# A change to a kernel

A Trainium2 kernel in raw Bass. Each change is traced through the code before it is run; then its result is given, and at the end why.

## The inputs

From the reference program:

~~~python
kernel_name = 'mk_conv_seq_d2_conv_nchw64_r4_22c021'
~~~

The reference program's inputs, by name, type and shape:

~~~text
x: float32 [8, 16, 64, 64]
L0_conv_ln_w: float32 [16]
L0_conv_ln_b: float32 [16]
L0_conv_dw_w: float32 [16, 1, 3, 3]
L0_conv_dw_b: float32 [16]
L0_conv_eca_w1: float32 [1, 1, 3]
L0_conv_eca_w2: float32 [1, 1, 3]
L0_conv_eca_w3: float32 [1, 1, 3]
L0_conv_eca_wc: float32 [1, 3, 3]
L0_conv_wq: float32 [16, 16]
L0_conv_wk: float32 [16, 16]
L0_conv_wv: float32 [16, 16]
L0_conv_down_w: float32 [8, 1, 2, 2]
L0_conv_down_b: float32 [8]
L0_conv_sa_w: float32 [1, 16]
L0_conv_sa_b: float32 [1]
L0_conv_po_w: float32 [16, 16]
L0_conv_po_b: float32 [16]
L1_conv_w_off: float32 [27, 16, 3, 3]
L1_conv_b_off: float32 [27]
L1_conv_w: float32 [16, 16, 3, 3]
L1_conv_b: float32 [16]
L1_conv_gamma: float32 [16]
L1_conv_beta: float32 [16]
~~~

## The kernel

This version passes the check below. Parts that the changes do not touch are left out, as marked.

~~~python
from contextlib import ExitStack
import numpy as np
import concourse.bass as bass
from concourse import mybir
F32 = mybir.dt.float32
ALU = mybir.AluOpType
ACT = mybir.ActivationFunctionType
AX = mybir.AxisListType
B, C, H, W = 8, 16, 64, 64
HW = H * W
P = B * C
WS = 8
NWR = H // WS
CS = C // 2
# ... lines 15 to 17 left out
K1 = WS * WS
K2 = (WS // 2) ** 2
CH = 512
NCH = HW // CH
RPC = CH // W
KK = 9
OC = 3 * KK
PAIRS = B // 2
BR = 4
NR = 2 * BR + 1
TOP = BR + 1
NBLK = -(-H // NR)
# ... lines 30 to 35 left out
THIRD = KK // 3 * NR
KEEP = THIRD + 3
ROUNDS = (3, 3, 2)
UB = 3
XS = (H + 2) * (W + 2)
_WCOLS = [("wq", C), ("wk", C), ("wv", C), ("po", C), ("sa", 1), ("woff", KK * OC), ("w", KK * C),
# ... lines 42 to 48 stand in the diff
    at, out = 0, {}
    for name, n in spec:
        out[name] = (at, at + n)
        at += n
    return out, at
WCOL, NWC = _columns(_WCOLS)
RCOL, NRC = _columns(_RCOLS)
CCOL, NCC = _columns(_CCOLS)
def constants():
    c = np.zeros((P, NCC), np.float32)
    def put(name, a):
        c[:a.shape[0], CCOL[name][0]:CCOL[name][1]] = a.reshape(a.shape[0], -1)
    p = np.arange(P)
    bm = (p[:, None] // C == np.arange(B)).astype(np.float32)
# ... lines 63 to 69 stand in the diff
    put("osum", (p[:, None] % C == p[None] % C).astype(np.float32))
    put("wide", np.concatenate([np.zeros((P, P - B)), bm / C, np.zeros((P, P - B))], axis=1))
    put("spread", (p[:, None, None] // B % 4 == np.arange(4)[None, :, None]) * (p[:, None, None] % B == p[None, None] // C))
    put("negx", -(p[:, None] % W).astype(np.float32))
    place = np.concatenate([[W * (g // 2) + OC * (g % 2) + k for k in range(OC)] for g in range(PAIRS)])
    ch = np.full(P, -1)
    ch[place] = np.arange(PAIRS * OC) % OC
    isx = (ch >= KK) & (ch < 2 * KK)
    put("kxadd", (isx * (ch % 3 - 1.0))[:, None].astype(np.float32))
    put("xg", isx[:, None] * (np.arange(CH) % W)[None].astype(np.float32))
    put("pick", (p[:, None] == place[None]).astype(np.float32))
    put("jrel", np.tile(np.arange(NR) - float(BR), (P, 1)))
    put("jabs", np.tile(np.arange(NBLK * NR) * 1.0, (P, 1)))
    y, k = np.meshgrid(np.arange(H), np.arange(KK), indexing="ij")
    put("yabs", (y - y % 2 + k // 3 - 1.0).reshape(1, -1) + (p // W)[:, None])
    put("eps_ln", np.full((P, 1), LN_EPS))
    put("eps_bn", np.full((P, 1), BN_EPS))
    return c, np.zeros((1, 1), np.float32)
def build(nc, x, wpack, rpack, boff, consts, selc, out):
    ctx = ExitStack()
    with ctx:
        def sb(name, shape, dt=F32):
            return ctx.enter_context(nc.sbuf_tensor(name, shape, dt))
        def sem(name):
            return ctx.enter_context(nc.semaphore(name))
# ... lines 95 to 110 left out
        def cutter(name, n):
            region, at = sb(name, [P, n]), [0]
            def cut(k):
                if k is None:
                    at[0] = 0
                    return None
                at[0] += k
                assert at[0] <= n, (name, at[0], n)
                return region[:, at[0] - k:at[0]]
# ... lines 120 to 122 left out
        qw = cut(HW)
        kw = cut(HW)
        vw = cut(HW)
        kv = cut(NWR * NWR * 2 * K2)
# ... lines 127 to 132 left out
        sxf = cut(KK * 2 * CH // 2)
        cut(8)
        z = sxf[:, 0:HW]
        px = sxf.rearrange("p (r a) -> p r a", r=PXR)
        aw = cut(H * KK * NR)
        img = cut(IR * KK * C)
# ... lines 139 to 152 stand in the diff
        xs_soon = cut2(PAIRS // 2 * XS)
        cut2(None)
        wt = cut2(2 * 2 * KK * W).rearrange("p (u q k s) -> p u q k s", u=2, q=2, k=KK)
        uu = cut2(UB * 2 * NA * C).rearrange("p (u o a) -> p u o a", u=2 * UB, o=C)
        band_rows = uu[:, 2].rearrange("p o a -> p (o a)").rearrange("p (k a) -> p k a", k=KK)
        def xs_of(g):
            return (xs_soon, xs_late)[g // 2][:, g % 2 * XS:(g % 2 + 1) * XS]
        py = x0t[:, 0:H * PAIRS * KK]
        x0 = x0t[:, :]
        PS = ctx.enter_context(nc.psum_tensor("PS", [P, 8, 512], F32))
# ... lines 163 to 166 left out
        def c_(name, parts=P):
            return cst[0:parts, CCOL[name][0]:CCOL[name][1]]
        def grid(flat, c):
            return flat.rearrange("p (r c) -> p r c", c=c)
        ident = c_("ident")
# ... lines 172 to 178 left out
        tap1 = two[:, 0, 0:WS * (W - 1)].rearrange("p (r c) -> p r c", c=W - 1)
        kv4 = kv.rearrange("p (w t k) -> p w t k", t=2, k=K2)
        def mid(ap, n):
            return ap.unsqueeze(1).to_broadcast([ap.shape[0], n, ap.shape[1]])
        def end(ap, n):
            return ap.unsqueeze(len(ap.shape)).to_broadcast(list(ap.shape) + [n])
        def done(n, per=1):
            return (n + 3) * per
        def free(n, per=1):
            return (n + 1) * per
        x_in, w_in, b_in = sem("x_in"), sem("w_in"), sem("b_in")
        bd_ready, pads_ready = sem("bd_ready"), sem("pads_ready")
        mu_ready, xc_ready, sq_ready, var_ready = sem("mu_ready"), sem("xc_ready"), sem("sq_ready"), sem("var_ready")
        std_ready, rstd_ready, xn_ready, ln_ready = sem("std_ready"), sem("rstd_ready"), sem("xn_ready"), sem("ln_ready")
        ext_ready = sem("ext_ready")
        rest_in, rb_ready = sem("rest_in"), sem("rb_ready")
        woff_zero = sem("woff_zero")
        qkv_ready, q_out, k_out, v_out = sem("qkv_ready"), sem("q_out"), sem("k_out"), sem("v_out")
        lead_step, lead_ready = sem("lead_step"), sem("lead_ready")
# ... lines 198 to 204 stand in the diff
        yc_ready, gate_ready, sg_ready, gx_ready = sem("yc_ready"), sem("gate_ready"), sem("sg_ready"), sem("gx_ready")
        y_used, po_ready, xl_ready = sem("y_used"), sem("po_ready"), sem("xl_ready")
        om_ready, om_out, tr_ready, py_out, mk_out = sem("om_ready"), sem("om_out"), sem("tr_ready"), sem("py_out"), sem("mk_out")
        slot_ready = sem("slot_ready")
        xs_in = [sem("xs_in%d" % j) for j in range(4)]
# ... lines 210 to 214 left out
        act_turn = sem("act_turn")
# ... lines 216 to 257 left out
        def _(sp):
# ... lines 259 to 288 left out
            def pass_px(p, g, band):
# ... lines 290 to 294 left out
                with sp.Fori(0, NCH - 1) as c:
# ... lines 296 to 299 left out
            with sp.Fori(0, 4) as n:
# ... lines 301 to 305 left out
        def _(pool):
            pool.memset(v0, 0.0).then_inc(pads_ready, 1)
            pool.memset(v1, 0.0).then_inc(pads_ready, 1)
            pool.wait_ge(pads_ready, 2)
            for h in range(2):
                pool.memset(v0[64 * h:64 * (h + 1), :, :, :, h, CS:CS + 1].rearrange("p u w a c -> p (u w a) c"), 1.0).then_inc(pads_ready, 1)
            pool.wait_ge(pads_ready, 4)
            pool.wait_ge(w_in, 48)
            pool.tensor_copy(v1.rearrange("p u w (b c) -> p (u w) b c", b=B)[:, :, :, 0:1],
                             c_("bmask").unsqueeze(1).unsqueeze(3).to_broadcast([P, 4, B, 1])).then_inc(pads_ready, 1)
            pool.memset(xp[:, :], 0.0).then_inc(pads_ready, 1)
            pool.tensor_tensor(wg[:, :, :], mid(w_("w"), PAIRS), end(c_("bmod"), KK * C), ALU.mult).then_inc(wg_ready, 1)
            pool.wait_ge(ln_ready, done(NCH - 1))
# ... lines 319 to 325 stand in the diff
            def four(i):
                for jj in range(4):
                    n, u = 4 * i + jj, jj % 2
# ... lines 329 to 342 stand in the diff
                pool.sem_inc(pool_turn, 1)
                rows = x13[:, bass.ds(WS * i + WS, WS), 1:W]
                pool.tensor_tensor(rows, rows, tap1, ALU.add).then_inc(lead_ready, 1)
            four(NWR - 1)
            pool.wait_ge(ye_out, done(31))
# ... lines 348 to 350 left out
            pool.sem_inc(gx_ready, 2)
            with pool.Fori(0, NCH // 2) as step:
                for u in range(2):
                    n = 2 * step + u
                    pool.wait_ge(sg_ready, done(n))
                    pool.sem_inc(pool_turn, 1)
                    pool.tensor_tensor(two[:, u, CH:], two[:, u, CH:], x1[:, bass.ds(n * CH, CH)], ALU.mult).then_inc(gx_ready, 1)
# ... lines 358 to 360 left out
            pool.sem_inc(ad_ready, 2)
            pool.sem_inc(aw_ready, 2)
            pool.sem_inc(fold_ready, 2)
            def stage(g, yc, u, h):
                pool.tensor_tensor(
                    two[:, u, :].rearrange("p (r h c) -> p r h c", h=2, c=W)[:, :, h, :],
                    xp3[:, bass.ds(RPC * yc + 1, RPC), 1:1 + W],
                    c_("bmask")[:, bass.ds(g + h * PAIRS, 1)].unsqueeze(2).to_broadcast([P, RPC, W]),
                    ALU.mult).then_inc(is_ready, 1)
            def difference(g, yc, rows_of_band):
                rows = bass.ds(RPC * yc, RPC)
                pool.tensor_tensor(
                    aw4[:, rows],
                    py4[:, rows, bass.ds(g, 1), :].rearrange("p r g k -> p (r g) k").unsqueeze(3).to_broadcast([P, RPC, KK, NR]),
                    mid(rows_of_band, RPC).unsqueeze(2).to_broadcast([P, RPC, KK, NR]), ALU.subtract).then_inc(ad_ready, 1)
            def modulate(n, g, yc):
                rows = bass.ds(RPC * yc, RPC)
                pool.wait_ge(ar_ready, done(n))
                pool.sem_inc(pool_turn, 1)
                pool.tensor_tensor(
                    aw4[:, rows], aw4[:, rows],
                    mk4[:, rows, bass.ds(g, 1), :].rearrange("p r g k -> p (r g) k").unsqueeze(3).to_broadcast([P, RPC, KK, NR]),
                    ALU.mult).then_inc(aw_ready, 1)
# ... lines 384 to 420 left out
        def _(dve):
# ... lines 422 to 430 left out
            bm = c_("bmask")
            v.tensor_scalar(bd[:, MEAN, :].rearrange("p (b c) -> p b c", b=B), end(bm, C), 1.0 / C, None, ALU.mult).then_inc(bd_ready, 1)
            def deviations(n, u):
                rows = bass.ds(n * RPC, RPC)
                dve.wait_ge(mu_ready, done(n))
                v.tensor_tensor(xe3[:, rows, 0:W], x03[:, rows, :], grid(PS[:, u, :], W), ALU.subtract).then_inc(xc_ready, 1)
            def normalise(n, u):
                rows = bass.ds(n * RPC, RPC)
                dve.wait_ge(rb_ready, done(n))
                v.tensor_tensor(xe3[:, rows, 0:W], xe3[:, rows, 0:W], grid(PS[:, u, :], W), ALU.mult).then_inc(xn_ready, 1)
# ... lines 441 to 443 left out
            for slot, name in ((WQ, "wq"), (WK, "wk"), (WV, "wv"), (PO, "po")):
                v.tensor_tensor(bd[:, slot, :].rearrange("p (b c) -> p b c", b=B), mid(w_(name), B), end(bm, C), ALU.mult).then_inc(bd_ready, 1)
            v.tensor_scalar(bd[:, SA, :].rearrange("p (b c) -> p b c", b=B), end(bm, C), w_("sa"), None, ALU.mult).then_inc(bd_ready, 1)
            dve.wait_ge(woff_zero, 2)
            for kx in range(3):
                part, e = slice(32 * kx, 32 * (kx + 1)), 2 * (kx % 2)
                v.tensor_tensor(
                    woff[part, :, 0:2 * OC].rearrange("p t (b k) -> p t b k", b=2),
                    w_("woff")[part].rearrange("p (t x k) -> p t x k", t=3, k=OC)[:, :, kx, :].unsqueeze(2).to_broadcast([32, 3, 2, OC]),
                    mid(c_("bmod")[part, e:e + 2], 3).unsqueeze(3).to_broadcast([32, 3, 2, OC]), ALU.mult).then_inc(bd_ready, 1)
            dve.wait_ge(b_in, 32)
            v.tensor_scalar(bcol[:, :], bcol[:, :], c_("kxadd"), None, ALU.add).then_inc(bd_ready, 1)
# ... lines 456 to 458 left out
            dve.wait_ge(sq_ready, done(NCH - 1))
            with dve.Fori(0, NCH // 2) as step:
                for u in range(2):
                    normalise(2 * step + u, u)
            def halve(n):
                dve.wait_ge(v_out, done(n))
                dve.wait_ge(k_out, done(n))
                for tap in range(4):
                    for t, src in enumerate((kw, vw)):
                        o = kv4[:, bass.ds(NWR * n, NWR), t, :].rearrange("p w (r s) -> p w r s", r=4)
                        s4 = src[:, bass.ds(n * CH, CH)].rearrange("p (w r a s b) -> p a b w r s", r=4, a=2, s=4, b=2)[:, tap // 2, tap % 2]
                        if tap == 0:
                            ins = v.tensor_scalar(o, s4, w_("down")[:, 0:1], w_("down_b") if t == 0 else 0.0, ALU.mult, ALU.add)
                        else:
                            dve.wait_ge(down_step, 8 * n + 2 * tap - 1 + t)
                            ins = v.scalar_tensor_tensor(o, s4, w_("down")[:, tap:tap + 1], o, ALU.mult, ALU.add)
                        ins.then_inc(down_step, 1)
            with dve.Fori(0, NCH) as n:
# ... lines 477 to 502 stand in the diff
                first, last = (isinstance(i, int) and i == e for e in (0, NWR - 1))
                before = 0 if first else (KK - 2) * i
                for t in which:
                    dy, dx = taps[t]
                    wcol = w_("dw")[:, 3 * (dy + 1) + dx + 1:3 * (dy + 1) + dx + 2]
                    above, below = int(first and dy < 0), int(last and dy > 0)
                    ca, cb = max(0, -dx), W - max(0, dx)
                    src = xe3[:, bass.ds(WS * i + above + dy, WS - above - below), ca + dx:cb + dx]
                    dst = x13[:, bass.ds(WS * i + above, WS - above - below), ca:cb]
                    if t == 0:
                        ins = v.tensor_scalar(dst, src, wcol, w_("dw_b"), ALU.mult, ALU.add)
                    else:
# ... lines 515 to 518 left out
                        ins = v.scalar_tensor_tensor(dst, src, wcol, dst, ALU.mult, ALU.add)
                    ins.then_inc(conv_step, 1)
            def four_steps(i, parts):
                for jj, which in enumerate(parts):
                    n = 4 * i + jj
                    started = not (isinstance(n, int) and n == 0)
                    scores(n, jj % 2)
# ... lines 526 to 538 left out
            dve.wait_ge(conv_step, (KK - 2) * NWR + 2)
            v.reduce_sum(small[:, 48 + NWR:49 + NWR], x1[:, (H - WS) * W:], axis=AX.X).then_inc(eca_step, 1)
            dve.wait_ge(eca_step, 1)
            dve.wait_ge(x1_sum, NWR - 1)
            v.reduce_sum(small[:, 0:1], small[:, 49:49 + NWR], axis=AX.X).then_inc(eca_step, 1)
            dve.wait_ge(eca_step, 2)
            v.tensor_scalar(small[:, 16:32], c_("ec"), small[:, 0:1], None, ALU.mult).then_inc(eca_step, 1)
# ... lines 546 to 549 left out
            for t in range(3):
                for j, d in enumerate((1, 2, 4)):
# ... lines 552 to 554 left out
                    if t == 0:
                        ins = v.tensor_scalar(zz, src, wc, None, ALU.mult)
                    else:
                        dve.wait_ge(eca_step, steps - 2)
                        ins = v.scalar_tensor_tensor(zz, src, wc, zz, ALU.mult, ALU.add)
                    ins.then_inc(eca_step, 1)
                    steps += 1
            for j in range(3):
                for t in range(3):
# ... lines 564 to 567 left out
                    if j == t == 0:
                        ins = v.tensor_scalar(acc, src, wc, None, ALU.mult)
                    else:
                        ins = v.scalar_tensor_tensor(acc, src, wc, acc, ALU.mult, ALU.add)
# ... lines 572 to 576 left out
            v.tensor_tensor(small[:, 32:48], PS[:, 6, 32:48], c_("ec"), ALU.mult).then_inc(eca_step, 1)
# ... lines 578 to 639 left out
            def interpolate(p, g, band):
                dve.wait_ge(aw_ready, p * NCH + NCH + LAST + 1)
                dve.sem_inc(dve_turn, 1)
                with dve.Fori(0, STEPS) as step:
# ... lines 644 to 647 left out
                    part = small[:, 16:48].rearrange("p (y o) -> p y o", y=2)
# ... lines 649 to 653 left out
            with dve.If(large == 0):
                interpolate_all()
                dve.wait_ge(os_ready, done(PAIRS * STEPS - 1))
                dve.sem_inc(ob_ready, 1)
            with dve.Else():
# ... lines 659 to 667 left out
                dve.sem_inc(ob_ready, 1)
            with dve.Fori(0, NCH) as n:
                dve.wait_ge(z_ready, done(n))
                dve.sem_inc(dve_turn, 1)
# ... lines 672 to 675 left out
            v.tensor_scalar(small[:, 4:5], PS[:, 6, 0:1], -1.0 / B, None, ALU.mult).then_inc(bn_step, 1)
# ... lines 677 to 679 left out
            v.scalar_tensor_tensor(small[:, 9:10], small[:, 5:6], small[:, 5:6], small[:, 3:4], ALU.mult, ALU.add).then_inc(bn_sq, 1)
# ... lines 681 to 683 left out
            v.tensor_tensor(small[:, 6:7], small[:, 6:7], w_("gamma"), ALU.mult).then_inc(bn_step, 1)
            dve.wait_ge(bn_step, 4)
            v.scalar_tensor_tensor(small[:, 7:8], small[:, 4:5], small[:, 6:7], w_("beta"), ALU.mult, ALU.add).then_inc(bn_aff, 1)
            with dve.Fori(0, 4) as n:
                dve.wait_ge(f_ready, n + 1)
                zc = z[:, bass.ds(n * 1024, 1024)]
                v.tensor_tensor(grid(zc, W), grid(zc, W), xp3[:, bass.ds(n * 16 + 1, 16), 1:1 + W], ALU.add).then_inc(r_ready, 1)
        @block.scalar
        def _(act):
            a = nc.scalar
            act.dma_start(wr[:, :], wpack).then_inc(w_in, 16)
            act.dma_start(rp[:, :], rpack.to_broadcast([P, NRC])).then_inc(w_in, 16)
# ... lines 696 to 702 stand in the diff
                act.wait_ge(xc_ready, done(n))
                act.wait_ge(var_ready, free(n))
                act.sem_inc(act_turn, 1)
                a.activation(grid(two[:, u, 0:CH], W), xe3[:, bass.ds(n * RPC, RPC), 0:W], ACT.Square).then_inc(sq_ready, 1)
            def affine(n):
                rows = xe3[:, bass.ds(n * RPC, RPC), 0:W]
                act.wait_ge(xn_ready, done(n))
                act.sem_inc(act_turn, 1)
                a.activation(rows, rows, ACT.Identity, bias=w_("ln_b"), scale=w_("ln_w")).then_inc(ln_ready, 1)
# ... lines 712 to 714 left out
            with act.Fori(1, NCH // 2) as step:
# ... lines 716 to 718 left out
            a.activation(rs, PS[:, 2, 0:HW // C], ACT.Sqrt, bias=c_("eps_ln")).then_inc(std_ready, 1)
            with act.Fori(0, NCH) as n:
                affine(n)
            with act.Fori(0, NCH // 2) as step:
                i = step * 2
                for u in range(2):
                    n = i + u
                    act.wait_ge(qkv_ready, done(n))
                    for dst, bank, s in ((kw, 2 + u, k_out), (vw, 4 + u, v_out), (qw, u, q_out)):
                        a.activation(dst[:, bass.ds(n * CH, CH)].rearrange("p (j r c) -> p r j c", j=NWR, r=WS),
                                     PS[:, bank, :].rearrange("p (r j c) -> p r j c", j=NWR, r=WS), ACT.Copy).then_inc(s, 1)
            def values(n, u):
                act.wait_ge(vt_ready, done(n))
# ... lines 732 to 740 stand in the diff
                a.activation(ee[:, u, :], ee[:, u, :], ACT.Exp, scale=SCALE).then_inc(exp_ready, 1)
            def probs(n, u):
                act.wait_ge(pt_ready, done(n))
                act.wait_ge(o_ready, free(n))
                a.activation(pts[:, u, 0:4, :].rearrange("p t k -> p (t k)"), PS[:, 6, :], ACT.Copy).then_inc(pt_out, 1)
                a.activation(pts[:, u, 4, :], PS[:, 7, 0:P], ACT.Copy).then_inc(pt_out, 1)
            def write(n, row, col):
# ... lines 748 to 765 stand in the diff
                    act.sem_inc(act_turn, 1)
                a.activation(x13[:, bass.ds(WS * i, WS), :], xe3[:, bass.ds(WS * i, WS), 0:W], ACT.Identity,
                             bias=w_("dw_b"), scale=w_("dw")[:, 4:5]).then_inc(lead_step, 1)
                a.activation(tap1, xe3[:, bass.ds(WS * i - 1, WS), 0:W - 1], ACT.Copy, scale=w_("dw")[:, 0:1]).then_inc(lead_step, 1)
            def row_sum(i):
                act.wait_ge(conv_step, (KK - 2) * (i + 1) + 2)
                act.sem_inc(act_turn, 1)
                rows = x1[:, bass.ds(i * CH, CH)]
                a.activation(rows, rows, ACT.Copy, accum_out=small[:, bass.ds(i + 49, 1)]).then_inc(x1_sum, 1)
            for n in range(4):
# ... lines 776 to 783 stand in the diff
                if n >= 2:
                    write(n - 2, SHIFT, 16 * (n - 2) + SHIFT)
            def four(i, last):
                for jj in range(4):
# ... lines 788 to 795 stand in the diff
                    if jj == 0 and not last:
                        lead(i + 1)
                    write(n - 2, WS * i + SHIFT - (WS if jj < 2 else 0), 16 * ((jj - 2) % 4) + SHIFT)
            with act.Fori(1, NWR - 1) as i:
                four(i, False)
            four(NWR - 1, True)
            probs(31, 1)
            write(30, WS * (NWR - 1) + SHIFT, 32 + SHIFT)
            write(31, WS * (NWR - 1) + SHIFT, 48 + SHIFT)
            act.wait_ge(eca_pre, 1)
            a.activation(ecab[:, 108:108 + C], ecab[:, 92:92 + C], ACT.Sigmoid).then_inc(eca_gate, 1)
            with act.Fori(0, NCH // 2) as step:
                i = step * 2
                for u in range(2):
                    n = i + u
                    act.wait_ge(gate_ready, done(n))
                    act.wait_ge(po_ready, free(n))
                    a.activation(two[:, u, CH:], PS[:, u, :], ACT.Sigmoid, bias=r_("sa_b")).then_inc(sg_ready, 1)
            def hats(n, i, loads):
                rows = px[:, GR * i:GR * (i + 1), :].rearrange("p q a -> p (q a)")
                act.wait_ge(px_in[i], 32 * loads)
                act.sem_inc(act_turn, 1)
                a.activation(rows, rows, ACT.Abs, bias=c_("negx")).then_inc(ab_ready, 1)
# ... lines 819 to 821 left out
            def slots_out(q, slot, b, bank):
                act.wait_ge(slot_ready, done(q))
                act.sem_inc(act_turn, 1)
                a.activation(img4[:, :, bass.ds(slot, ROUNDS[b]), :].rearrange("p k r o -> p r k o"),
                             PS[:, bank, 0:KK * C * ROUNDS[b]].rearrange("p (r k o) -> p r k o", k=KK, o=C), ACT.Copy).then_inc(row_out, 1)
            def image_chunk(n, yc, u):
                act.wait_ge(im_ready, done(n))
                act.sem_inc(act_turn, 1)
                for b, k in enumerate((3, 3, 2)):
                    a.activation(img4[:, :, bass.ds(RPC * yc + TOP + 3 * b, k), :].rearrange("p k r o -> p r k o"),
                                 PS[:, 4 * u + b, 0:144 * k].rearrange("p (r k o) -> p r k o", k=KK, o=C),
                                 ACT.Copy).then_inc(im_out, 1)
# ... lines 834 to 851 left out
            def weights_ahead():
                def pair(g, last, chunks):
                    def chunk(c, u):
                        s = g * NCH + c
                        first, end = (isinstance(c, int) and c == e for e in (0, NCH - 1))
# ... lines 857 to 921 left out
        def _(pe):
            def mm(o, l, r, start=True, stop=True):
                return nc.tensor.matmul(o, l, r, start=start, stop=stop)
            for s, n in ((rb_ready, 2), (mu_ready, 2), (var_ready, 2), (qkv_ready, 2), (s_ready, 2), (vt_ready, 2), (pt_ready, 2), (o_ready, 2),
                         (ot_ready, 2), (gate_ready, 2), (y_used, 2), (po_ready, 2), (om_ready, 4), (tr_ready, 2), (im_ready, 2), (slot_ready, 2),
                         (t_ready, 4), (ot2_ready, 2)):
                pe.sem_inc(s, n)
            pe.wait_ge(x_in, 16)
            pe.wait_ge(bd_ready, 1)
            def means(n, u):
                pe.wait_ge(xc_ready, free(n))
                mm(PS[:, u, :], bd[:, MEAN, :], x0[:, bass.ds(n * CH, CH)]).then_inc(mu_ready, 1)
            def variances(n, u):
                pe.wait_ge(sq_ready, done(n))
                for q in (2 * n, 2 * n + 1):
                    at = CCOL["wide"][0] + P - B - B * q
                    ins = mm(PS[:, 2, 0:HW // C], cst[:, at:at + P], two[:, u, HW // C * (q % 2):HW // C * (q % 2 + 1)],
                             start=q == 0, stop=q == C - 1)
                ins.then_inc(var_ready, 1)
# ... lines 941 to 948 left out
            for n in range(NCH):
                pe.wait_ge(xc_ready, done(min(n, 1) + NCH - 2))
                pe.wait_ge(xn_ready, free(n))
                for q in (2 * n, 2 * n + 1):
                    part, at = slice(32 * (q // 4), 32 * (q // 4 + 1)), CCOL["spread"][0] + P * (q % 4)
                    ins = mm(PS[:, n % 2, HW // C * (q % 2):HW // C * (q % 2 + 1)], cst[part, at:at + P], rs[part, :])
                ins.then_inc(rb_ready, 1)
            pe.wait_ge(bd_ready, 11)
            pe.wait_ge(ext_ready, 2)
            with pe.Fori(0, NCH // 2) as step:
                i = step * 2
                for u in range(2):
                    n = i + u
                    pe.wait_ge(q_out, free(n))
                    pe.wait_ge(k_out, free(n))
                    pe.wait_ge(v_out, free(n))
                    src = xe3[:, bass.ds(n * WS + SHIFT, WS), SHIFT:SHIFT + W]
                    mm(PS[:, u, :], bd[:, WQ, :], src)
# ... lines 967 to 988 stand in the diff
            def attend(n, u):
                pe.wait_ge(pt_out, done(n, 2))
                pe.wait_ge(vt_out, done(n, 3))
                pe.wait_ge(on_ready, 2 * n + 4)
# ... lines 993 to 1007 stand in the diff
                values(n, n % 2)
                if n >= 2:
# ... lines 1010 to 1023 stand in the diff
            back(31, 1)
            pe.wait_ge(pt_out, done(31, 2))
            pe.wait_ge(eca_step, 3)
            mm(PS[0:B, 6, 0:C], c_("bmask"), small[:, 16:32]).then_inc(eca_sum, 1)
            pe.wait_ge(eca_gate, 1)
            pe.wait_ge(eca_step, 4)
            pe.wait_ge(pt_out, done(31, 2))
            mm(PS[:, 6, 32:48], cst[0:B, CCOL["bmt"][0]:CCOL["bmt"][1]], ecab[:, 108:108 + C]).then_inc(eca_back, 1)
            def gate(n):
                u = n % 2
                pe.wait_ge(yc_ready, done(n))
                pe.wait_ge(sg_ready, free(n))
                mm(PS[:, u, :], bd[:, SA, :], two[:, u, 0:CH]).then_inc(gate_ready, 1)
                if n >= 4:
                    pe.wait_ge(xl_ready, done(n - 4))
                mm(PS[:, 2 + n % 4, :], bd[:, PO, :], two[:, u, 0:CH], stop=False).then_inc(y_used, 1)
            gate(0)
            gate(1)
            for n in range(NCH):
                pe.wait_ge(gx_ready, done(n))
                mm(PS[:, 2 + n % 4, :], bd[:, PO, :], two[:, n % 2, CH:], start=False).then_inc(po_ready, 1)
# ... lines 1045 to 1047 left out
            def offsets(n, u):
                pe.wait_ge(om_out, free(n, 2))
                for h in range(2):
                    for ky in range(3):
                        for side in range(2):
                            ins = mm(PS[W * side:W * (side + 1), 2 * h + u, :], woff[0:96, ky, :],
                                     grid(xs_of(2 * h + side), W + 2)[0:96, n * RPC + ky:n * RPC + ky + RPC, 0:W], start=ky == 0, stop=ky == 2)
                    ins.then_inc(om_ready, 1)
            def image_rows(g, y, bank, b):
                for r in range(ROUNDS[b]):
                    for h in range(2):
                        part = slice(W * h, W * (h + 1))
                        ins = mm(PS[part, bank, KK * C * r:KK * C * (r + 1)], xp3[part, y + 3 * b + r + 1, 1:1 + W], wg[part, g, :])
# ... lines 1061 to 1066 left out
            def to_samples(n, u):
# ... lines 1068 to 1070 left out
                for r in range(RPC):
                    for h in range(2):
                        q, line = r % 2, 2 * (r // 2) + h
                        ins = mm(PS[64 * q:64 * (q + 1), 4 + line // 4, (line % 4) * PAIRS * OC:(line % 4 + 1) * PAIRS * OC],
# ... lines 1075 to 1087 left out
            def image_chunk(n, u):
                pe.wait_ge(is_ready, done(n, 2))
                pe.wait_ge(im_out, free(n, 3))
                for r in range(RPC):
                    ins = image_row(4 * u + r // 3, 144 * (r % 3), u, r)
# ... lines 1093 to 1096 left out
            def taps(n, u, rows_of):
                pe.wait_ge(wt_ready, done(n))
                for t in range(3):
                    pe.wait_ge(u_ready, 3 * n + t + 1)
                    pe.sem_inc(pe_turn, 1)
                    for k in range(3 * t, 3 * t + 3):
                        for h, q in ((0, 0), (1, 1), (0, 1), (1, 0)):
                            image, row = slice(W * h, W * (h + 1)), slice(W * q, W * (q + 1))
                            ins = mm(PS[row, 2 * t + h, 144 * (k % 3):144 * (k % 3 + 1)], wt[image, u, q, k, :], rows_of(k, q)[image])
# ... lines 1106 to 1113 left out
            def sample_all():
                def pair(g):
# ... lines 1116 to 1139 left out
            for n in range(NCH):
                pe.wait_ge(z_ready, free(n))
                for r in range(SPC):
                    for h in range(2):
                        line = RPC * n + 2 * r + h
                        ins = mm(PS[64 * h:64 * (h + 1), n % 2, P * r:P * (r + 1)], osam[:, PAIRS * C * line:PAIRS * C * (line + 1)], ident)
# ... lines 1146 to 1150 left out
def kernel(**inputs):
# ... lines 1152 to 1167 left out
    arrays = {
        "x": a["x"],
        "wpack": np.tile(np.concatenate([parts[n] for n, _ in _WCOLS], axis=1), (B, 1)),
        "rpack": np.concatenate([rows[n].reshape(1, -1) for n, _ in _RCOLS], axis=1),
        "boff": np.tile(a[L1 + "b_off"][:, None], (PAIRS, 1)),
# ... lines 1173 to 1180 left out
~~~

## The check

Each version is built for the chip and then run in the instruction-level simulator with its race detector on. The run must end, and the outputs must be finite and agree with the reference within bounds. A version can fail by a data race, a semaphore race, a deadlock, NaN or inf, wrong values, a read of memory that it has not written, or a refusal by the build. The simulator fills memory that was never written with NaN and refuses most reads of bytes that still belong to an earlier tile.

## Change 1, to the kernel above

~~~diff
--- before.py
+++ after.py
@@ -42,7 +42,7 @@
           ("ln_w", 1), ("ln_b", 1), ("dw_b", 1), ("po_b", 1), ("dw", KK), ("down", 4), ("down_b", 1),
           ("b", 1), ("gamma", 1), ("beta", 1)]
 _RCOLS = [("w1", 3), ("w2", 3), ("w3", 3), ("wc", 9), ("sa_b", 1)]
-_CCOLS = [("ident", P), ("eps_ln", 1), ("eps_bn", 1), ("bmask", B), ("bmod", PAIRS), ("h0", B), ("h1", B), ("ec", C), ("wide", 2 * P - B), ("spread", 4 * P), ("bmt", P), ("osum", P),
+_CCOLS = [("ident", P), ("eps_ln", 1), ("eps_bn", 1), ("bmask", B), ("bmod", PAIRS), ("e0", 2), ("e1", 2), ("h1", B), ("ec", C), ("wide", 2 * P - B), ("spread", 4 * P), ("bmt", P), ("osum", P),
           ("negx", 1), ("kxadd", 1), ("xg", CH), ("pick", PAIRS * OC), ("jrel", NR),
           ("jabs", NBLK * NR), ("yabs", H * KK)]
 def _columns(spec):
@@ -63,7 +63,9 @@
     put("ident", np.eye(P, dtype=np.float32))
     put("bmask", bm)
     put("bmod", bm[:, :PAIRS] + bm[:, PAIRS:])
-    put("h0", bm * (p[:, None] % C < CS))
+    pair = (p[:, None] // C % 2 == np.arange(2)).astype(np.float32)
+    put("e0", pair * (p[:, None] % C < CS))
+    put("e1", pair * (p[:, None] % C >= CS))
     put("h1", bm * (p[:, None] % C >= CS))
     put("ec", (p[:, None] % C == np.arange(C)).astype(np.float32))
     put("bmt", bm.T)
@@ -139,14 +141,12 @@
         bns = aw[:, 0:6 * NCH]
         mk = cut(H * PAIRS * KK)
         cut2 = cutter("region2", 2 * 2 * KK * W + UB * 2 * NA * C)
-        kb = cut2(2 * 2 * B * K1).rearrange("p (u w k) -> p u w k", u=2, w=2)
-        kvb = cut2(2 * 2 * 2 * B * K2).rearrange("p (u w t k) -> p u w t k", u=2, w=2, t=2)
+        kb = cut2(2 * 2 * 2 * (K1 + K2)).rearrange("p (u w k) -> p u w k", u=2, w=2)
+        vb = cut2(2 * 2 * B * K2).rearrange("p (u w k) -> p u w k", u=2, w=2)
         ee = cut2(2 * B * (K1 + K2)).rearrange("p (u k) -> p u k", u=2)
         pts = cut2(2 * 5 * P).rearrange("p (u t k) -> p u t k", u=2, t=5)
         v0 = cut2(2 * 2 * P).rearrange("p (u w a b c) -> p u w a b c", u=2, w=2, a=4, b=2)
         v1 = cut2(2 * 2 * P).rearrange("p (u w k) -> p u w k", u=2, w=2)
-        qs = cut2(2 * 2 * K1).rearrange("p (u w k) -> p u w k", u=2, w=2)
-        vs = cut2(2 * 2 * 2 * K1).rearrange("p (u w d k) -> p u w d k", u=2, w=2, d=2)
         on = cut2(2 * P).rearrange("p (u k) -> p u k", u=2)
         sm = cut2(2 * 3 * 2 * B).rearrange("p (u t k) -> p u t k", u=2, t=3)
         cut2(None)
@@ -198,7 +198,7 @@
         down_step, conv_step, eca_step = sem("down_step"), sem("conv_step"), sem("eca_step")
         x1_sum = sem("x1_sum")
         eca_sum, eca_pre, eca_gate, eca_back = sem("eca_sum"), sem("eca_pre"), sem("eca_gate"), sem("eca_back")
-        staged, q_staged, s_ready, vt_ready, max_ready = sem("staged"), sem("q_staged"), sem("s_ready"), sem("vt_ready"), sem("max_ready")
+        staged, s_ready, vt_ready, max_ready = sem("staged"), sem("s_ready"), sem("vt_ready"), sem("max_ready")
         sub_ready, exp_ready, rcp_ready = sem("sub_ready"), sem("exp_ready"), sem("rcp_ready")
         vt_out, pt_ready, pt_out, o_ready = sem("vt_out"), sem("pt_ready"), sem("pt_out"), sem("o_ready")
         on_ready, ot_ready, ye_out, yext_ready = sem("on_ready"), sem("ot_ready"), sem("ye_out"), sem("yext_ready")
@@ -319,7 +319,7 @@
             pool.tensor_copy(xe3[:, H:HE, 0:W], xe3[:, 0:SHIFT, 0:W]).then_inc(ext_ready, 1)
             pool.wait_ge(ext_ready, 1)
             pool.tensor_copy(xe3[:, :, W:HE], xe3[:, :, 0:SHIFT]).then_inc(ext_ready, 1)
-            pool.sem_inc(staged, 4)
+            pool.sem_inc(staged, 6)
             pool.wait_ge(k_out, done(NCH - 1))
             pool.wait_ge(q_out, done(NCH - 1))
             pool.wait_ge(v_out, done(NCH - 1))
@@ -329,14 +329,19 @@
                     pool.wait_ge(vt_ready, free(n))
                     pool.sem_inc(pool_turn, 1)
                     pool.tensor_tensor(
-                        kb[:, u].rearrange("p w (b k) -> p w b k", b=B),
-                        kw[:, bass.ds(n * 2 * K1, 2 * K1)].rearrange("p (w k) -> p w k", w=2).unsqueeze(2).to_broadcast([P, 2, B, K1]),
-                        mid(c_("h0"), 2).unsqueeze(3).to_broadcast([P, 2, B, K1]), ALU.mult).then_inc(staged, 1)
+                        kb[:, u, :, 0:2 * K1].rearrange("p w (b k) -> p w b k", b=2),
+                        kw[:, bass.ds(n * 2 * K1, 2 * K1)].rearrange("p (w k) -> p w k", w=2).unsqueeze(2).to_broadcast([P, 2, 2, K1]),
+                        mid(c_("e0"), 2).unsqueeze(3).to_broadcast([P, 2, 2, K1]), ALU.mult).then_inc(staged, 1)
                     pool.wait_ge(down_step, 8 * NCH)
+                    halved = kv[:, bass.ds(n * 4 * K2, 4 * K2)].rearrange("p (w t k) -> p w t k", w=2, t=2)
                     pool.tensor_tensor(
-                        kvb[:, u].rearrange("p w t (b k) -> p (w t) b k", b=B),
-                        kv[:, bass.ds(n * 4 * K2, 4 * K2)].rearrange("p (w k) -> p w k", w=4).unsqueeze(2).to_broadcast([P, 4, B, K2]),
-                        mid(c_("h1"), 4).unsqueeze(3).to_broadcast([P, 4, B, K2]), ALU.mult).then_inc(staged, 1)
+                        kb[:, u, :, 2 * K1:].rearrange("p w (b k) -> p w b k", b=2),
+                        halved[:, :, 0, :].unsqueeze(2).to_broadcast([P, 2, 2, K2]),
+                        mid(c_("e1"), 2).unsqueeze(3).to_broadcast([P, 2, 2, K2]), ALU.mult).then_inc(staged, 1)
+                    pool.tensor_tensor(
+                        vb[:, u].rearrange("p w (b k) -> p w b k", b=B),
+                        halved[:, :, 1, :].unsqueeze(2).to_broadcast([P, 2, B, K2]),
+                        mid(c_("h1"), 2).unsqueeze(3).to_broadcast([P, 2, B, K2]), ALU.mult).then_inc(staged, 1)
             with pool.Fori(0, NWR - 1) as i:
                 four(i)
                 pool.wait_ge(lead_step, 2 * i + 2)
@@ -477,26 +482,27 @@
                 halve(n)
             def scores(n, u):
                 dve.wait_ge(s_ready, done(n))
-                s0 = PS[:, u, :].rearrange("p (b k) -> p b k", b=B)
-                s1 = PS[:, 2, 0:P].rearrange("p (b k) -> p b k", b=B)
-                v.reduce_max(sm[:, u, 0, 0:B], s0, axis=AX.X).then_inc(max_ready, 1)
-                v.reduce_max(sm[:, u, 0, B:2 * B], s1, axis=AX.X).then_inc(max_ready, 1)
+                s0 = PS[:, 0:4, 0:2 * K1].rearrange("p r (e k) -> p r e k", e=2)
+                s1 = PS[:, 0:4, 2 * K1:2 * (K1 + K2)].rearrange("p r (e k) -> p r e k", e=2)
+                top = sm[:, u, 0, :].rearrange("p (t r e) -> p t r e", t=2, e=2)
+                v.tensor_reduce(top[:, 0], s0, AX.X, ALU.max).then_inc(max_ready, 1)
+                v.tensor_reduce(top[:, 1], s1, AX.X, ALU.max).then_inc(max_ready, 1)
                 dve.wait_ge(pt_ready, free(n))
                 dve.wait_ge(max_ready, done(n, 2))
-                v.tensor_tensor(ee[:, u, 0:B * K1].rearrange("p (b k) -> p b k", b=B), s0,
-                                end(sm[:, u, 0, 0:B], K1), ALU.subtract).then_inc(sub_ready, 1)
-                v.tensor_tensor(ee[:, u, B * K1:].rearrange("p (b k) -> p b k", b=B), s1,
-                                end(sm[:, u, 0, B:2 * B], K2), ALU.subtract).then_inc(sub_ready, 1)
+                v.tensor_tensor(ee[:, u, 0:B * K1].rearrange("p (r e k) -> p r e k", e=2, k=K1), s0,
+                                end(top[:, 0], K1), ALU.subtract).then_inc(sub_ready, 1)
+                v.tensor_tensor(ee[:, u, B * K1:].rearrange("p (r e k) -> p r e k", e=2, k=K2), s1,
+                                end(top[:, 1], K2), ALU.subtract).then_inc(sub_ready, 1)
             def invert(n, u):
                 dve.wait_ge(o_ready, done(n))
                 v.reciprocal(sm[:, u, 2, :].rearrange("p (t b) -> p t b", t=2),
-                             PS[:, 3, CS:CS + 2 * (P - CS)].rearrange("p (t k) -> p t k", t=2)[:, :, 0:P - CS:C]).then_inc(rcp_ready, 1)
+                             PS[:, 4, CS:CS + 2 * (P - CS)].rearrange("p (t k) -> p t k", t=2)[:, :, 0:P - CS:C]).then_inc(rcp_ready, 1)
             def normalise_heads(n, u):
                 dve.wait_ge(rcp_ready, done(n))
                 dve.wait_ge(ot_ready, free(n))
                 for hd in range(2):
                     v.tensor_tensor(on[:, u, :].rearrange("p (b c) -> p b c", b=B)[:, :, CS * hd:CS * (hd + 1)],
-                                    PS[:, 3, hd * P:(hd + 1) * P].rearrange("p (b c) -> p b c", b=B)[:, :, CS * hd:CS * (hd + 1)],
+                                    PS[:, 4, hd * P:(hd + 1) * P].rearrange("p (b c) -> p b c", b=B)[:, :, CS * hd:CS * (hd + 1)],
                                     end(sm[:, u, 2, B * hd:B * (hd + 1)], CS), ALU.mult).then_inc(on_ready, 1)
             taps = [(0, 0)] + [(dy, dx) for dy in (-1, 0, 1) for dx in (-1, 0, 1) if (dy, dx) != (0, 0)]
             def conv_taps(which, i):
@@ -696,7 +702,7 @@
             act.wait_ge(woff_zero, 2)
             for half in range(2):
                 act.dma_start(bcol[W * half:W * half + 2 * OC, :], boff[2 * OC * half:2 * OC * (half + 1), :]).then_inc(b_in, 16)
-            for s, n in ((k_out, 2), (q_staged, 4), (ln_ready, 2), (sq_ready, 2), (q_out, 2), (v_out, 2), (exp_ready, 2), (vt_out, 6), (pt_out, 4),
+            for s, n in ((k_out, 2), (ln_ready, 2), (sq_ready, 2), (q_out, 2), (v_out, 2), (exp_ready, 2), (vt_out, 6), (pt_out, 4),
                          (ye_out, 2), (sg_ready, 2), (row_out, 2), (fi_out, 2), (mk_out, 4), (py_out, 4), (im_out, 6), (ab_ready, 2), (wt_ready, 2), (aa_ready, 2), (ar_ready, 2), (z_ready, 2)):
                 act.sem_inc(s, n)
             def squares(n, u):
@@ -732,9 +738,9 @@
                 act.wait_ge(o_ready, free(n))
                 for h in range(2):
                     a.activation(v0[64 * h:64 * (h + 1), u, :, :, h, 0:CS],
-                                 PS[64 * h:64 * (h + 1), 4, 0:256].rearrange("p (w a b c) -> p w a b c", w=2, a=4, b=2)[:, :, :, h, 0:CS],
+                                 PS[64 * h:64 * (h + 1), 5, 0:256].rearrange("p (w a b c) -> p w a b c", w=2, a=4, b=2)[:, :, :, h, 0:CS],
                                  ACT.Copy).then_inc(vt_out, 1)
-                a.activation(v1[:, u].rearrange("p w (b c) -> p (w b) c", b=B)[:, :, CS:], PS[:, 4, 256:512].rearrange("p (b c) -> p b c", c=C)[:, :, CS:],
+                a.activation(v1[:, u].rearrange("p w (b c) -> p (w b) c", b=B)[:, :, CS:], PS[:, 5, 256:512].rearrange("p (b c) -> p b c", c=C)[:, :, CS:],
                              ACT.Copy).then_inc(vt_out, 1)
             def exps(n, u):
                 act.wait_ge(sub_ready, done(n, 2))
@@ -748,18 +754,10 @@
                 act.wait_ge(ot_ready, done(n))
                 for_rows = ye3[:, bass.ds(row, WS), col:col + 2 * WS] if not isinstance(row, int) else ye3[:, row:row + WS, col:col + 2 * WS]
                 a.activation(for_rows.rearrange("p r (w c) -> p w r c", w=2),
-                             PS[:, 5, 0:P].rearrange("p (w r c) -> p w r c", w=2, r=WS), ACT.Copy).then_inc(ye_out, 1)
+                             PS[:, 7, P:2 * P].rearrange("p (w r c) -> p w r c", w=2, r=WS), ACT.Copy).then_inc(ye_out, 1)
             act.wait_ge(pads_ready, 6)
-            def stage(n, u):
-                act.wait_ge(vt_ready, free(n))
-                act.sem_inc(act_turn, 1)
-                a.activation(qs[:, u], qw[:, bass.ds(n * 2 * K1, 2 * K1)].rearrange("p (w k) -> p w k", w=2), ACT.Copy).then_inc(q_staged, 1)
-                a.activation(vs[:, u], vw[:, bass.ds(n * 2 * K1, 2 * K1)].rearrange("p (w k) -> p w k", w=2).unsqueeze(2).to_broadcast([P, 2, 2, K1]),
-                             ACT.Copy).then_inc(q_staged, 1)
             act.wait_ge(v_out, done(NCH - 1))
             act.wait_ge(q_out, done(NCH - 1))
-            for n in range(2):
-                stage(n, n)
             def lead(i):
                 if not isinstance(i, int):
                     act.wait_ge(lead_ready, i - 1)
@@ -776,8 +774,6 @@
                 if n >= 1:
                     probs(n - 1, (n - 1) % 2)
                 values(n, n % 2)
-                if n >= 1:
-                    stage(n + 1, (n + 1) % 2)
                 exps(n, n % 2)
                 if n == 0:
                     lead(1)
@@ -788,8 +784,6 @@
                     n = 4 * i + jj
                     probs(n - 1, (jj - 1) % 2)
                     values(n, jj % 2)
-                    if not last or jj < 3:
-                        stage(n + 1, (jj + 1) % 2)
                     exps(n, jj % 2)
                     if jj == 1:
                         row_sum(i - 1)
@@ -967,22 +961,27 @@
                     mm(PS[:, 2 + u, :], bd[:, WK, :], src)
                     mm(PS[:, 4 + u, :], bd[:, WV, :], src).then_inc(qkv_ready, 1)
             def scores(n, u):
-                pe.wait_ge(staged, done(n, 2))
-                pe.wait_ge(q_staged, done(n, 2))
+                pe.wait_ge(staged, done(n, 3))
                 pe.wait_ge(sub_ready, 2 * n + 4)
-                for w in range(2):
-                    mm(PS[64 * w:64 * (w + 1), u, :], qs[:, u, w, :], kb[:, u, w, :])
-                    ins = mm(PS[64 * w:64 * (w + 1), 2, 0:P], qs[:, u, w, :], kvb[:, u, w, 0, :])
+                for r in range(B // 2):
+                    part = slice(32 * r, 32 * (r + 1))
+                    for w in range(2):
+                        at = (2 * n + w) * K1
+                        ins = mm(PS[64 * w:64 * (w + 1), r, 0:2 * (K1 + K2)], qw[part, at:at + K1], kb[part, u, w, :])
                 ins.then_inc(s_ready, 1)
             def values(n, u):
                 pe.wait_ge(vt_out, 3 * n + 6)
                 for w in range(2):
-                    nc.tensor.transpose(PS[:, 4, w * P:(w + 1) * P], vs[:, u, w].rearrange("p d k -> p (d k)"), ident)
-                    ins = nc.tensor.transpose(PS[:, 4, 256 + w * P:256 + (w + 1) * P], kvb[:, u, w, 1, :], ident)
+                    at = (2 * n + w) * K1
+                    for d in range(2):
+                        mm(PS[64 * d:64 * (d + 1), 5, w * P:(w + 1) * P], vw[:, at:at + K1], ident)
+                for w in range(2):
+                    ins = nc.tensor.transpose(PS[:, 5, 256 + w * P:256 + (w + 1) * P], vb[:, u, w, :], ident)
                 ins.then_inc(vt_ready, 1)
             def probs(n, u):
                 pe.wait_ge(exp_ready, done(n))
                 pe.wait_ge(pt_out, 2 * n + 4)
+                pe.wait_ge(ye_out, n + 1)
                 for t in range(5):
                     ins = nc.tensor.transpose(PS[:, 6, P * t:P * (t + 1)] if t < 4 else PS[:, 7, 0:P], ee[:, u, P * t:P * (t + 1)], ident)
                 ins.then_inc(pt_ready, 1)
@@ -993,15 +992,17 @@
                 for w in range(2):
                     part = slice(64 * w, 64 * (w + 1))
                     for t in range(4):
-                        mm(PS[part, 3, 32 * t:32 * (t + 1)], pts[:, u, t, part],
+                        mm(PS[part, 4, 32 * t:32 * (t + 1)], pts[:, u, t, part],
                            v0[:, u, w, t].rearrange("p b c -> p (b c)"))
-                    ins = mm(PS[part, 3, P:2 * P], pts[:, u, 4, part], v1[:, u, w, :])
+                    ins = mm(PS[part, 4, P:2 * P], pts[:, u, 4, part], v1[:, u, w, :])
                 ins.then_inc(o_ready, 1)
             def back(n, u):
                 pe.wait_ge(on_ready, done(n, 2))
-                pe.wait_ge(ye_out, n + 2)
-                nc.tensor.transpose(PS[:, 5, 0:P], on[:, u, :], ident).then_inc(ot_ready, 1)
-            for n in range(4):
+                pe.wait_ge(pt_out, done(min(n + 1, 31), 2))
+                nc.tensor.transpose(PS[:, 7, P:2 * P], on[:, u, :], ident).then_inc(ot_ready, 1)
+            pe.wait_ge(q_out, done(NCH - 1))
+            pe.wait_ge(v_out, done(NCH - 1))
+            for n in range(32):
                 scores(n, n % 2)
                 if n >= 1:
                     probs(n - 1, (n - 1) % 2)
@@ -1010,14 +1011,6 @@
                     back(n - 2, n % 2)
                 if n >= 1:
                     attend(n - 1, (n - 1) % 2)
-            with pe.Fori(1, NWR) as i:
-                for jj in range(4):
-                    n = 4 * i + jj
-                    scores(n, jj % 2)
-                    probs(n - 1, (jj - 1) % 2)
-                    values(n, jj % 2)
-                    back(n - 2, jj % 2)
-                    attend(n - 1, (jj - 1) % 2)
             probs(31, 1)
             back(30, 0)
             attend(31, 1)
~~~

### Trace

1. Hunks in order.
- `_CCOLS`: `h0` (8 columns) gives way to `e0`, `e1` (2 each), and `constants()` fills them.
- Region2: `kb` shrinks to 640 columns; `kvb`, `qs`, `vs` go; `vb` (512 columns) comes.
- Semaphores: `q_staged` goes.
- Pool: `staged` starts at 6, with three increments per n into `kb` and `vb`.
- DVE `scores`: reads banks 0 to 3 and uses `tensor_reduce`; the heads' output is read in bank 4.
- ACT: `values` reads bank 5, `write` reads bank 7 columns 128 to 255, and `stage` with its calls goes.
- PE: `scores` reads `qw` in four 32-row parts; `values` reads `vw` and `vb`; `probs` gains a `ye_out` wait; `attend` uses bank 4; `back` moves to bank 7 and swaps its `ye_out` wait for a `pt_out` wait; the loop is unrolled to 32.

2. Constants and space. NCC drops by 4. `kb` needs 2·2·2·80 = 640, split into u, w, k=160; `vb` needs 2·2·8·16 = 512. Region2's attention part shrinks. `e0` is written under its own name by `put` and arrives through `w_in`, on which the pool waits for 48. No printed line reads `h0` any more.

3. Are the score values right? In part r the 32 partitions hold batches 2r and 2r+1. `pair` is `p // C % 2 == e`, so column block e keeps only batch 2r+e. Columns 0 to 127 use channels below CS, and 128 to 159 use the halved k with channels from CS up. DVE reads `PS[:, 0:4, 0:128]` as (r, e, k), so b = 2r+e, the order that `ee` had before. `top` is 16 = 2·4·2. `qw` is stored window after window by `q_out`, and `at = (2n+w)*64` picks the same columns that `stage` copied. Values agree.

4. Are the operands legal? Parts start at 0, 32, 64 and 96, and outputs at partitions 0 and 64; the Trainium skill, on TensorE tiling, allows 32-row tiles at those starts. Different row tiles of one tiling mode must not write one bank and quadrant at the same time. Here row tile r writes bank r alone, and its two w matmuls differ only in column tile. 160 fp32 fit a bank. The DVE subtract has one PSUM input and three free dimensions. The pool touches only SBUF. The printed lines do not settle the argument order of `tensor_reduce`, though output, input, axis, op is plausible.

5. Is `staged` consistent? It starts at 6, and n=0 ends at 9 = done(0,3); n=31 ends at 102 = done(31,3). The pool overwrites slot u only after `vt_ready` reaches free(n) = n+1, which is values(n-2). On PE that follows scores(n-2), so `kb` and `vb` have both been read. `staged` closes.

6. Scores banks are now single-buffered. `pe.wait_ge(sub_ready, 2 * n + 4)`: n-1 finishes at 2(n-1)+6 = 2n+4, so all DVE reads of n-1 are over. For n=0 it needs 4, the starting level by the `done` convention. Banks 0 to 5 were last read by the QKV copies; PE now waits for `q_out` and `v_out` done(7), and the pool's staging waits for `k_out`. These also order the first PE reads of `qw` and `vw`.

7. `values`: `vw[:, at:at+K1]` against `ident` gives the transposed block, written to partitions 64d. This matches the old duplicated transpose. Bank 5 is reused after `vt_out` 3n+6 = done(n-1,3). Bank 4 is rewritten by attend(n) after `on_ready` 2n+4 = done(n-1,2). Both close.

8. Bank 7 now has two tenants: probs in columns 0 to 127 and back in 128 to 255. ACT reads both halves while PE writes both, so ordering must hold per bank.
- probs(m) waits `pt_out` 2m+4 = done(m-1,2) and `ye_out` m+1 = done(m-2). Middle trip, probs(10): write(8) is over. back(9) has not been issued yet, since iteration 11 issues probs(10) before back(9). No ACT read is left in the bank.
- back(m) waits `pt_out` done(m+1,2), so ACT has finished probs(m+1)'s read. Its own half was last read by write(m-1), and the old wait `ye_out, n + 2` = done(m-1) is gone. In the same iteration probs(m+1) waited `ye_out` m+2 = done(m-1), so the loop is covered.

9. Can these waits lock? In iteration n, back(n-2) waits for ACT probs(n-1), whose own waits are for `pt_ready` from PE's earlier probs(n-1) and `o_ready` done(n-3). probs(n-1) waits for write(n-3), which ACT runs at its iteration n-1 after PE's back(n-3). All are earlier in the order. No cycle in the printed lines.

10. Does the cover of step 8 reach the tail? PE ends `probs(31,1)`, `back(30,0)`, `attend(31,1)`, `back(31,1)`.
- back(30): probs(31) waited `ye_out` 32 = done(29). Covered.
- back(31): no probs(32) exists. It waits `on_ready` done(31,2) = 68 and `pt_out` done(min(32,31),2) = done(31,2) = 68. The old version waited `ye_out` 33 = done(30) here; nothing now does.
ACT ends `probs(31, 1)`, `write(30, ...)`, `write(31, ...)`. write(30) reads `PS[:, 7, P:2 * P]` after `ot_ready` 33, and it comes after the probs(31) copies that raise `pt_out` to 68. Thus `pt_out` says nothing about write(30).

11. Could another chain order write(30) before back(31)? `on_ready` 68 comes from normalise_heads(31), which waits `rcp_ready` and `ot_ready` free(31) = 32, met by back(29). `rcp_ready` follows `o_ready` from attend(31), and that waits `pt_out` done(31,2), `vt_out` done(31,3) and `on_ready` 66. None includes `ye_out` 33. The printed DVE wait on `x1_sum` concerns row_sum up to i=6, which ACT runs before write(30). Some DVE lines in `four_steps` are left out; the printed lines give no order.

12. So write(30) on ACT reads bank 7, columns 128 to 255, and back(31) on PE overwrites those bytes with no edge between them. In time DVE's invert and normalise may usually let the read finish first, but nothing enforces that. The Trainium skill's PSUM page says two engines in one bank and quadrant collide without arbitration, and that PSUM must be semaphore-guarded by bank.

13. Weighing: the missing order exists on every schedule, only at the last window pair. Layout, counts and the steady loop close. The race detector should report PE's last transpose against ACT's read in write(30). A smaller doubt is the build's view of the 32-row, 64-column tiles and of `tensor_reduce`. Forecast: a data race.

Verdict before the run: it fails with a data race (chance of passing: 13 in 100).

### Result

The version failed with a data race.

~~~text
PsumBankConflict: PSUM bank conflict (core 0): PE WRITE(PS) and the earlier Activation READ(PS) both use PSUM bank 7, partitions 0-31, and nothing orders them: the earlier instruction is Activation instruction #289 and engine PE is only synchronized with Activation instructions through #288.
Prior Instruction I-4431 : ACT Activation wait:S[ot_ready]>=33 out=[dt.float32@region_set+27172:[[27904, 128], [8, 2], [68, 8], [1, 8]]] in=[dt.float32@PS_set+3712:[[4096, 128], [1, 128]], 0, 1, 0] func=ActivationFunctionType.Copy  update:S[ye_out]++1
Current Instruction I-7327 :  PE Matmult wait:S[pt_out]>=68 out=[dt.float32@PS_set+3712:[[4096, 128], [1, 128]]] in=[dt.float32@cst_set:[[2465, 128], [1, 128]], dt.float32@region2_set+4864:[[10080, 128], [1, 128]]] start_tensor_calc=True stop_tensor_calc=True is_transpose=True tile_size=(128, 128) tile_position=(0, 0)  update:S[ot_ready]++1
~~~

## Trying a fix

Steps 10 to 12 found it. I-4431 is `write(30)`: `ot_ready` 33, columns 128 to 255 of bank 7, raising `ye_out`. I-7327 is `back(31)`, whose `pt_out` 68 reaches ACT #288 but not #289. The dropped `ye_out, n + 2`, here 33, must return beside `pt_out`.

~~~diff
--- before.py
+++ after.py
@@ -999,4 +999,5 @@
             def back(n, u):
                 pe.wait_ge(on_ready, done(n, 2))
+                pe.wait_ge(ye_out, n + 2)
                 pe.wait_ge(pt_out, done(min(n + 1, 31), 2))
                 nc.tensor.transpose(PS[:, 7, P:2 * P], on[:, u, :], ident).then_inc(ot_ready, 1)
~~~

For `back(31)` the wait is `ye_out` 33, raised by `write(30)`, which needs only `back(30)`, so it cannot lock. In the loop `probs(n + 1)` already waited for the same count, so nothing tightens there. `pt_out` stays for the other half of bank 7. No count or space changes. The remaining risk lies later: `qw` and `vw` are now read by PE, and left-out lines reuse memory and semaphores. A pass is likely. Chance of passing: 83 in 100.

The patched version passed the check.

The run confirms that the race is gone and no other fault shows; the patched version was not run on a chip. The patch cures the fault: it gives up only the overlap of `back(31)` with `write(30)`, and all of the change stays.

## Why change 1 failed

The rule, from the Trainium skill's PSUM page: accesses of two engines to one bank and quadrant must be ordered, since a collision corrupts data without arbitration. Before the change, `pe.wait_ge(ye_out, n + 2)` gave that order on every trip, the last included. On a chip (not run) the attend, reciprocal and normalise chain likely lets the read finish first, but nothing guarantees it.

The trace in hindsight. The forecast was right, by the reported cause. Step 10 decided it, and step 11 closed the other chains: `ot_ready` free(31) = 32 is met by back(29), and `on_ready` 66 precedes attend(31). The patched version settles the doubts about `tensor_reduce` and the 32-row tiles for build and simulator, and the race message settles that the left-out `four_steps` lines gave no order. The deadlock argument of step 9 rested on printed lines, and the passing run agrees.

To carry over. When a reuse wait is dropped because a later-numbered step on the same queue carries it, check the last trip, where that step does not exist and a clamped index such as `min(n + 1, 31)` may name an event before the read to be protected.
